# First batch row peeled out of each engine's loop, with a helper that leaves out semaphore waits whose count is a known zero

A Trainium2 kernel in raw Bass, reviewed for correctness before it was run.

## The reference

~~~python
import numpy as np
import jax
import jax.numpy as jnp
def _softmax(x, axis=-1):
    return jax.nn.softmax(x, axis=axis)
def _gelu(x):
    return jax.nn.gelu(x, approximate=True)
def _silu(x):
    return jax.nn.silu(x)
def _sigmoid(x):
    return jax.nn.sigmoid(x)
def _layernorm(x, axis=-1, eps=1e-05):
    m = jnp.mean(x, axis=axis, keepdims=True)
    v = jnp.var(x, axis=axis, keepdims=True)
    return (x - m) / jnp.sqrt(v + eps)
def _scatter_add(tgt, idx, src, axis=0):
    return tgt.at[idx].add(src)
def _segment_sum(src, seg, n):
    return jax.ops.segment_sum(src, seg, n)
kernel_name = 'mk_adaln_d1_jaxref_r4_0bc225'
def setup_inputs(seed: int=0):
    np.random.seed(seed)
    _w = jnp.asarray
    def _L0_attn_setup():
        import jax, jax.numpy as jnp
        import numpy as np
        D_MODEL = 256
        N_HEAD = 8
        D_X = 64
        EPS = 1e-06
        key = jax.random.key(seed)
        ks = jax.random.split(key, 7)
        B, L = (4, 2048)
        x = jax.random.normal(ks[0], (B, L, D_MODEL), dtype=jnp.float32)
        s_qkv = 1.0 / np.sqrt(D_MODEL)
        w_qkv = jax.random.uniform(ks[1], (D_MODEL, 3 * N_HEAD * D_X), dtype=jnp.float32, minval=-s_qkv, maxval=s_qkv)
        b_qkv = jax.random.uniform(ks[2], (3 * N_HEAD * D_X,), dtype=jnp.float32, minval=-s_qkv, maxval=s_qkv)
        s_fc = 1.0 / np.sqrt(N_HEAD * D_X)
        w_fc = jax.random.uniform(ks[3], (N_HEAD * D_X, D_MODEL), dtype=jnp.float32, minval=-s_fc, maxval=s_fc)
        b_fc = jax.random.uniform(ks[4], (D_MODEL,), dtype=jnp.float32, minval=-s_fc, maxval=s_fc)
        gamma = jnp.ones((D_MODEL,), dtype=jnp.float32)
        beta = jnp.zeros((D_MODEL,), dtype=jnp.float32)
        return {'x': x, 'w_qkv': w_qkv, 'b_qkv': b_qkv, 'w_fc': w_fc, 'b_fc': b_fc, 'gamma': gamma, 'beta': beta}
    _L0_attn_in = _L0_attn_setup()
    def _L0_ffn_setup():
        import jax, jax.numpy as jnp
        import numpy as np
        DIM = 256
        def _reference_tuple_inner(x, W_r, W_k, W_v, mu_r, mu_k):
            B, T, C = x.shape
            x_prev = jnp.concatenate([jnp.zeros((B, 1, C), x.dtype), x[:, :-1, :]], axis=1)
            xr = mu_r * x + (1.0 - mu_r) * x_prev
            xk = mu_k * x + (1.0 - mu_k) * x_prev
            r = jax.nn.sigmoid(jnp.einsum('btc,dc->btd', xr, W_r))
            k = jnp.einsum('btc,dc->btd', xk, W_k)
            k_act = jnp.square(jax.nn.relu(k))
            out = r * jnp.einsum('btc,dc->btd', k_act, W_v)
            new_state = x[:, -1, :]
            return (out, new_state)
        key = jax.random.key(seed)
        ks = jax.random.split(key, 6)
        B, T, C = (8, 512, DIM)
        x = jax.random.normal(ks[0], (B, T, C), dtype=jnp.float32)
        s = 1.0 / np.sqrt(C)
        W_r = jax.random.uniform(ks[1], (C, C), jnp.float32, -s, s)
        W_k = jax.random.uniform(ks[2], (C, C), jnp.float32, -s, s)
        W_v = jax.random.uniform(ks[3], (C, C), jnp.float32, -s, s)
        mu_r = jax.random.uniform(ks[4], (C,), jnp.float32)
        mu_k = jax.random.uniform(ks[5], (C,), jnp.float32)
        return {'x': x, 'W_r': W_r, 'W_k': W_k, 'W_v': W_v, 'mu_r': mu_r, 'mu_k': mu_k}
    _L0_ffn_in = _L0_ffn_setup()
    _L0_c = _w((lambda *s: np.random.randn(*s).astype(np.float32) * 0.05)(8, 256))
    _L0_wmod = _w((lambda *s: np.random.randn(*s).astype(np.float32) * 0.05)(256, 6 * 256) * 256 ** (-0.5))
    _d = {'L0_attn_x': _L0_attn_in['x'], 'L0_attn_w_qkv': _L0_attn_in['w_qkv'], 'L0_attn_b_qkv': _L0_attn_in['b_qkv'], 'L0_attn_w_fc': _L0_attn_in['w_fc'], 'L0_attn_b_fc': _L0_attn_in['b_fc'], 'L0_attn_gamma': _L0_attn_in['gamma'], 'L0_attn_beta': _L0_attn_in['beta'], 'L0_ffn_W_r': _L0_ffn_in['W_r'], 'L0_ffn_W_k': _L0_ffn_in['W_k'], 'L0_ffn_W_v': _L0_ffn_in['W_v'], 'L0_ffn_mu_r': _L0_ffn_in['mu_r'], 'L0_ffn_mu_k': _L0_ffn_in['mu_k'], 'L0_c': _L0_c, 'L0_wmod': _L0_wmod}
    _x0 = _d['L0_attn_x']
    _d['L0_attn_x'] = jax.random.normal(jax.random.fold_in(jax.random.key(seed), 1), (8, 2048, 256), dtype=_x0.dtype)
    del _x0
    return _d
def reference(L0_attn_x, L0_attn_w_qkv, L0_attn_b_qkv, L0_attn_w_fc, L0_attn_b_fc, L0_attn_gamma, L0_attn_beta, L0_ffn_W_r, L0_ffn_W_k, L0_ffn_W_v, L0_ffn_mu_r, L0_ffn_mu_k, L0_c, L0_wmod):
    def _L0_attn_ref(x, w_qkv, b_qkv, w_fc, b_fc, gamma, beta):
        import jax, jax.numpy as jnp
        import numpy as np
        D_MODEL = 256
        N_HEAD = 8
        D_X = 64
        EPS = 1e-06
        B, L, D = x.shape
        H, dx = (N_HEAD, D_X)
        qkv = x @ w_qkv + b_qkv
        q, k, v = jnp.split(qkv, 3, axis=-1)
        q = q.reshape(B, L, H, dx).transpose(0, 2, 1, 3)
        k = k.reshape(B, L, H, dx).transpose(0, 2, 1, 3)
        v = v.reshape(B, L, H, dx).transpose(0, 2, 1, 3)
        scores = jnp.einsum('bhld,bhle->bhde', q, k) / jnp.sqrt(jnp.asarray(dx, x.dtype))
        attn = jax.nn.softmax(scores, axis=-1)
        out = jnp.einsum('bhld,bhde->bhle', v, attn)
        out = out.transpose(0, 2, 1, 3).reshape(B, L, H * dx)
        out = out @ w_fc + b_fc
        out = out + x
        mu = jnp.mean(out, axis=-1, keepdims=True)
        var = jnp.mean(jnp.square(out - mu), axis=-1, keepdims=True)
        out = (out - mu) * jax.lax.rsqrt(var + EPS) * gamma + beta
        return out
    def _L0_ffn_ref(x, W_r, W_k, W_v, mu_r, mu_k):
        import jax, jax.numpy as jnp
        import numpy as np
        DIM = 256
        def _reference_tuple_inner(x, W_r, W_k, W_v, mu_r, mu_k):
            B, T, C = x.shape
            x_prev = jnp.concatenate([jnp.zeros((B, 1, C), x.dtype), x[:, :-1, :]], axis=1)
            xr = mu_r * x + (1.0 - mu_r) * x_prev
            xk = mu_k * x + (1.0 - mu_k) * x_prev
            r = jax.nn.sigmoid(jnp.einsum('btc,dc->btd', xr, W_r))
            k = jnp.einsum('btc,dc->btd', xk, W_k)
            k_act = jnp.square(jax.nn.relu(k))
            out = r * jnp.einsum('btc,dc->btd', k_act, W_v)
            new_state = x[:, -1, :]
            return (out, new_state)
        return _reference_tuple_inner(x, W_r, W_k, W_v, mu_r, mu_k)[0]
    x = L0_attn_x
    mod = (_silu(L0_c) @ L0_wmod).reshape(L0_c.shape[0], 6, 1, -1)
    sa, ca, ga, sb, cb, gb = (mod[:, 0], mod[:, 1], mod[:, 2], mod[:, 3], mod[:, 4], mod[:, 5])
    ga = (2 * (ga >= 0) - 1) * jnp.maximum(jnp.abs(ga), 0.25)
    gb = (2 * (gb >= 0) - 1) * jnp.maximum(jnp.abs(gb), 0.25)
    h = _layernorm(x, axis=-1) * (1 + ca) + sa
    x = x + ga * _L0_attn_ref(h, L0_attn_w_qkv, L0_attn_b_qkv, L0_attn_w_fc, L0_attn_b_fc, L0_attn_gamma, L0_attn_beta)
    h = _layernorm(x, axis=-1) * (1 + cb) + sb
    x = x + gb * _L0_ffn_ref(h, L0_ffn_W_r, L0_ffn_W_k, L0_ffn_W_v, L0_ffn_mu_r, L0_ffn_mu_k)
    return x
_drawn_inputs = setup_inputs
def setup_inputs(seed=0):
    import zlib
    import numpy as np
    out = dict(_drawn_inputs(seed))
    spreads = {'L0_attn_gamma': (1.0, 0.2), 'L0_attn_beta': (0.0, 0.362)}
    factors = {'L0_attn_b_qkv': 5.515,
     'L0_attn_b_fc': 8.0,
     'L0_ffn_W_r': 8.0,
     'L0_ffn_W_k': 3.093,
     'L0_ffn_W_v': 2.83,
     'L0_ffn_mu_r': 8.0,
     'L0_ffn_mu_k': 5.086}
    for name, (base, spread) in spreads.items():
        noise = np.random.default_rng([zlib.crc32(name.encode()), seed]).standard_normal(out[name].shape)
        drawn = base * np.exp(spread * noise) if base else spread * noise
        out[name] = jnp.asarray(drawn.astype(out[name].dtype))
    for name, factor in factors.items():
        out[name] = (out[name] * factor).astype(out[name].dtype)
    return out
~~~

## The kernel before

This version passed the check below.

Parts that the change does not touch are left out, as marked.

~~~python
from contextlib import ExitStack
import concourse.bass as bass
from concourse import mybir
F32 = mybir.dt.float32
ALU = mybir.AluOpType
ACT = mybir.ActivationFunctionType
AX = mybir.AxisListType.X
P = 128
def adaln_block(nc, x, w_qkv, b_qkv, w_fc, b_fc, gamma, beta, w_r, w_k, w_v, mu_r, mu_k, c, wmod, out):
    B, L, D = x.shape
    HD = w_fc.shape[0]
    DX = 64
    H = HD // DX
    KD = D // P
    NP = H // 2
    CT = 512
    CH = L // CT
    NT = CT // P
    LAST = D - 1
    QK = 2 * HD
    SM_SCALE = float(DX) ** -0.5
    EPS_LN, EPS_ATT = 1e-5, 1e-6
# ... lines 23 to 25 left out
    with ExitStack() as ctx:
        def sb(name, shape):
            return ctx.enter_context(nc.sbuf_tensor(name, shape, F32))
        def bank(name):
            return ctx.enter_context(nc.psum_tensor(name, [P, 512], F32))
        def sem(name):
            return ctx.enter_context(nc.semaphore(name))
# ... lines 33 to 54 left out
        scratch = nc.dram_tensor("row_scratch", [B, 4 * D + QK + D], F32)
# ... lines 56 to 83 left out
        sq_junk = ctx.enter_context(nc.sbuf_tensor("sq_junk", [P, NT, D], mybir.dt.bfloat16))
# ... lines 85 to 102 left out
        NR = 5 * D + QK
# ... lines 104 to 149 left out
        m_done = sem("m_done")
        m_ready = sem("m_ready")
        x_loaded = [sem(f"x_loaded{j}") for j in range(CH)]
        st_a_done = sem("st_a_done")
# ... lines 154 to 161 left out
        ve_o_done = sem("ve_o_done")
        rs_o_ready = sem("rs_o_ready")
        t_done = sem("t_done")
        x2_ready = sem("x2_ready")
        st_2_done = sem("st_2_done")
        ag_2_step = sem("ag_2_step")
        rs_2_ready = sem("rs_2_ready")
        z2_ready = sem("z2_ready")
        z2_turned = sem("z2_turned")
        h2_ready = sem("h2_ready")
        dif_done = sem("dif_done")
        xk_ready = sem("xk_ready")
        xr_ready = sem("xr_ready")
        k_done = sem("k_done")
        k_pos_ready = sem("k_pos_ready")
        k_act_ready = sem("k_act_ready")
        r_done = sem("r_done")
        th_ready = sem("th_ready")
        o_done = sem("o_done")
        ro_ready = sem("ro_ready")
        y_ready = sem("y_ready")
        y_stored = [sem(f"y_stored{s}") for s in range(2)]
        block = ctx.enter_context(nc.Block())
        @block.sync
        def _(sp):
            def load_x(b, j):
                sp.dma_start(x_in[:, j], x_v[b, j]).then_inc(x_loaded[j], 16)
            def load_rows(b):
                src = scratch[b, 0:4 * D].partition_broadcast(P)
                sp.dma_start(rows[:].rearrange("p r d -> p (r d)"), src).then_inc(rows_loaded, 16)
                sp.dma_start(wqk_aug[P - 1:P, KD - 1, :], scratch[b, 4 * D:4 * D + QK].unsqueeze(0)).then_inc(edge_loaded, 16)
                sp.dma_start(res[P - 1:P, KD - 1, :], scratch[b, 4 * D + QK:5 * D + QK].unsqueeze(0)).then_inc(edge_loaded, 16)
            def next_x(b, j):
                sp.wait_ge(z_ready, CH * (b - 1) + j + 1)
                sp.wait_ge(xb_ready, CH * (b - 1) + j + 1)
                load_x(b, j)
            def next_rows(b):
                sp.wait_ge(xb_ready, CH * b)
                sp.wait_ge(now_ready, b)
                sp.wait_ge(m_ready, b)
                load_rows(b)
            def store_y(b, j):
                sp.wait_ge(y_ready, CH * b + j + 1)
                sp.dma_start(out_v[b, j], y[:, j % 2]).then_inc(y_stored[j % 2], 16)
            sp.dma_start(c_sb, c).then_inc(c_loaded, 16)
            sp.dma_start(wmod_sb, wmod.rearrange("(k p) n -> p k n", p=P)).then_inc(wmod_loaded, 16)
            for j in range(CH):
                load_x(0, j)
            sp.dma_start(w_ffn[:, 0], w_r.rearrange("(k p) n -> p k n", p=P)).then_inc(ffn_loaded, 16)
            sp.dma_start(w_ffn[:, 1], w_k.rearrange("(k p) n -> p k n", p=P)).then_inc(ffn_loaded, 16)
            sp.dma_start(w_ffn[:, 2], w_v.rearrange("(k p) n -> p k n", p=P)).then_inc(ffn_loaded, 16)
            sp.wait_ge(row8_ready, 1)
            sp.dma_start(scratch[:, :], row8).then_inc(row8_stored, 16)
            sp.wait_ge(row8_stored, 16)
            load_rows(0)
            for j in range(CH):
                next_x(1, j)
            with sp.Fori(0, B - 2) as b:
                next_rows(b + 1)
                next_x(b + 2, 0)
                next_x(b + 2, 1)
                store_y(b, 0)
                next_x(b + 2, 2)
                next_x(b + 2, 3)
                for j in range(1, CH):
                    store_y(b, j)
            next_rows(B - 1)
            for b in (B - 2, B - 1):
                for j in range(CH):
                    store_y(b, j)
            for s in range(2):
                sp.wait_ge(y_stored[s], 16 * B * CH // 2)
        @block.gpsimd
        def _(pool):
            def build_constants():
                nc.gpsimd.memset(ident[:], 0.0).then_inc(pool_step, 1)
                nc.gpsimd.memset(ident_c[:], -1.0 / D).then_inc(pool_step, 1)
                nc.gpsimd.memset(last_c[:], -1.0 / D).then_inc(pool_step, 1)
                pool.wait_ge(pool_step, 3)
                nc.gpsimd.affine_select(out=ident[:], in_=ident[:], compare_op=ALU.not_equal, fill=1.0, base=0,
                                        pattern=[[-1, P]], channel_multiplier=1).then_inc(ident_ready, 1)
                nc.gpsimd.affine_select(out=ident_c[:], in_=ident_c[:], compare_op=ALU.not_equal, fill=1.0 - 1.0 / D,
                                        base=0, pattern=[[P, KD], [-1, D]], channel_multiplier=1).then_inc(const_ready, 1)
                nc.gpsimd.memset(last_c[:, LAST:D], 1.0 - 1.0 / D).then_inc(const_ready, 1)
                nc.gpsimd.memset(half[:], 0.5).then_inc(const_ready, 1)
                nc.gpsimd.memset(quarter[:], 0.25).then_inc(const_ready, 1)
                nc.gpsimd.memset(eps_att[:], EPS_ATT).then_inc(const_ready, 1)
                nc.gpsimd.memset(neg_half[:], -0.5).then_inc(const_ready, 1)
                nc.gpsimd.memset(attn[:], 0.0).then_inc(const_ready, 1)
                nc.gpsimd.memset(h2t[:, :, 0:1], 0.0).then_inc(const_ready, 1)
                nc.gpsimd.memset(z[:, :, :, LAST:D], 1.0).then_inc(const_ready, 1)
                pool.wait_ge(const_ready, 9)
            def layernorm_factors(i, st, ag, st_done, ag_step, ready, eps):
                pool.wait_ge(st_done, i + 1)
                nc.gpsimd.tensor_tensor(ag[:, 0], st[:, :, 1], st[:, :, 4], ALU.add)
                nc.gpsimd.tensor_tensor(ag[:, 1], st[:, :, 1], st[:, :, 4], ALU.subtract)
                nc.gpsimd.tensor_tensor(ag[:, 2], st[:, :, 2], st[:, :, 5], ALU.add).then_inc(ag_step, 1)
                pool.wait_ge(ag_step, 4 * i + 1)
                nc.gpsimd.tensor_tensor(ag[:, 3], ag[:, 0], half[:], ALU.mult)
                nc.gpsimd.tensor_tensor(ag[:, 4], ag[:, 1], ag[:, 1], ALU.mult)
                nc.gpsimd.tensor_scalar(ag[:, 5], ag[:, 2], 1.0 / D, eps, ALU.mult, ALU.add).then_inc(ag_step, 1)
                pool.wait_ge(ag_step, 4 * i + 2)
                nc.gpsimd.tensor_tensor(ag[:, 4], ag[:, 4], quarter[:], ALU.mult).then_inc(ag_step, 1)
                pool.wait_ge(ag_step, 4 * i + 3)
                nc.gpsimd.tensor_tensor(ag[:, 6], ag[:, 4], ag[:, 5], ALU.add).then_inc(ag_step, 1)
                pool.wait_ge(ag_step, 4 * i + 4)
                nc.gpsimd.tensor_tensor(ag[:, 7], ag[:, 6], neg_half[:], ALU.pow).then_inc(ready, 1)
            def rstd_a(b, j):
                layernorm_factors(CH * b + j, st_a[:, j], ag_a[:, j], st_a_done, ag_a_step, rs_a_ready, EPS_LN)
            def rstd_2(b, j):
                layernorm_factors(CH * b + j, st_2[:, j % 2], ag_2[:, j % 2], st_2_done, ag_2_step, rs_2_ready, EPS_LN)
            def rstd_o(b, j):
                i, s = CH * b + j, j % 2
                pool.wait_ge(ssq_ready, i + 1)
                nc.gpsimd.tensor_tensor(ve_o[:, s], ssq[:, s], eps_att[:], ALU.add).then_inc(ve_o_done, 1)
                pool.wait_ge(ve_o_done, i + 1)
                nc.gpsimd.tensor_tensor(rs_o[:, s], ve_o[:, s], neg_half[:], ALU.pow).then_inc(rs_o_ready, 1)
            def make_xb(b, j, first=False):
                pool.wait_ge(x_loaded[j], 16 * (b + 1))
                pool.wait_ge(rows_loaded, 16 * (b + 1))
                if not first:
                    pool.wait_ge(x2_ready, CH * (b - 1) + j + 1)
                nc.gpsimd.tensor_tensor(xb[:, j], x_in[:, j], rows[:, 2].unsqueeze(1).to_broadcast([P, NT, D]),
                                        ALU.add).then_inc(xb_ready, 1)
            def prep_wv(b):
                pool.wait_ge(rows_loaded, 16 * (b + 1))
                pool.wait_ge(m_ready, b)
                nc.gpsimd.tensor_tensor(wv_mod[:], wv_t[:], rows[:, 0].unsqueeze(1).to_broadcast([P, NP, D]),
                                        ALU.mult).then_inc(wv_step, 1)
                pool.wait_ge(wv_step, b + 1)
                nc.gpsimd.tensor_tensor(wv_aug[:, :, 0:LAST], wv_mod[:, :, 0:LAST],
                                        wv_mod[:, :, LAST:D].to_broadcast([P, NP, LAST]), ALU.subtract)
                nc.gpsimd.tensor_copy(wv_aug[:, :, LAST], vb_col[:, :, b]).then_inc(wv_ready, 1)
            def square_k(b, j):
                i = CH * b + j
                pool.wait_ge(k_pos_ready, 2 * i + 2)
                nc.gpsimd.tensor_tensor(k_act[:], k_act[:], k_act[:], ALU.mult).then_inc(k_act_ready, 1)
            def add_y(b, j):
                i, s = CH * b + j, j % 2
                pool.wait_ge(ro_ready, 2 * i + 2)
                nc.gpsimd.tensor_tensor(y[:, s], y[:, s], x2[:, j], ALU.add).then_inc(y_ready, 1)
            def row_steps(b, last):
                n = b + 1
                if not last:
                    rstd_a(n, 0)
                    rstd_a(n, 1)
                rstd_o(b, 0)
                if not last:
                    make_xb(n, 0)
# ... lines 311 to 322 left out
                if not last:
                    make_xb(n, 2)
                rstd_2(b, 2)
                add_y(b, 0)
                square_k(b, 1)
                rstd_o(b, 3)
                if not last:
                    make_xb(n, 3)
                rstd_2(b, 3)
                add_y(b, 1)
                square_k(b, 2)
                add_y(b, 2)
                square_k(b, 3)
                add_y(b, 3)
            build_constants()
            for j in range(CH):
                rstd_a(0, j)
            pool.wait_ge(w_copied, 5)
            pool.wait_ge(vb_ready, 1)
            prep_wv(0)
            for j in range(CH):
                make_xb(0, j, first=True)
            with pool.Fori(0, B - 1) as b:
                row_steps(b, False)
            row_steps(B - 1, True)
        @block.scalar
        def _(act):
            def load_weights():
                act.dma_start(wqkv_sb[:], w_qkv.rearrange("(k p) n -> p k n", p=P)).then_inc(wqkv_loaded, 16)
                act.dma_start(bqk8, b_qkv[0:QK].partition_broadcast(B)).then_inc(small_loaded, 16)
                act.dma_start(gamma8, gamma.partition_broadcast(B)).then_inc(small_loaded, 16)
                act.dma_start(beta8, beta.partition_broadcast(B)).then_inc(small_loaded, 16)
                act.dma_start(bfc8, b_fc.partition_broadcast(B)).then_inc(small_loaded, 16)
                act.dma_start(wqk_last[:], w_qkv[LAST, 0:QK].partition_broadcast(P)).then_inc(small_loaded, 16)
                with nc.allow_non_contiguous_dma(reason="three short vectors onto partitions"):
                    act.dma_start(bv_col[:], b_qkv[QK:3 * HD].rearrange("(n p) -> p n", p=P)).then_inc(small_loaded, 16)
                    act.dma_start(mu_col[:, 0], mu_r.rearrange("(k p) -> p k", p=P)).then_inc(small_loaded, 16)
                    act.dma_start(mu_col[:, 1], mu_k.rearrange("(k p) -> p k", p=P)).then_inc(small_loaded, 16)
                act.dma_start(wfc_c[:], w_fc.rearrange("(n p) d -> p n d", p=P)).then_inc(wfc_loaded, 16)
            def setup():
                act.wait_ge(c_turned, 1)
                nc.scalar.activation(th_c[:], work[0][:, 0:KD * B], ACT.Tanh, scale=0.5).then_inc(c_tanh, 1)
                for n, (dst, src) in enumerate([
                        (wv_t[:, 0:2], gram), (wv_t[:, 2:4], att[0]),
                        (w_ffn_t[:, 0], work[0]), (w_ffn_t[:, 1], work[1]), (w_ffn_t[:, 2], work[2])]):
                    act.wait_ge(w_turned, n + 1)
                    nc.scalar.activation(dst.rearrange("p a d -> p (a d)"), src[:], ACT.Copy).then_inc(w_copied, 1)
            def copy_z_t(b, j):
                i = CH * b + j
                for h in range(KD):
                    act.wait_ge(z_turned, 2 * i + h + 1)
                    nc.scalar.activation(z_t[:, j, h], tr[h][:], ACT.Copy).then_inc(z_t_ready, 1)
            def copy_gram(b):
                act.wait_ge(gram_done, b + 1)
                nc.scalar.activation(g_sb[:].rearrange("p k d -> p (k d)"), gram[:], ACT.Copy).then_inc(g_ready, 1)
            def copy_gq(b):
                for m in range(KD):
                    act.wait_ge(gq_done, 2 * b + m + 1)
                    nc.scalar.activation(gq[:, m], work[1 + m][:], ACT.Copy).then_inc(gq_ready, 1)
            def exps(b):
                act.wait_ge(s_dif_ready, b + 1)
                nc.scalar.activation(s_exp[:], s_dif[:], ACT.Exp, scale=SM_SCALE).then_inc(exp_done, 1)
            def copy_pv(b):
                for g in range(2):
                    act.wait_ge(pv_done, 2 * b + g + 1)
                    nc.scalar.activation(pv_t[:, 2 * g:2 * g + 2].rearrange("p n d -> p (n d)"), work[1 + g][:],
                                         ACT.Copy).then_inc(pv_ready, 1)
            def squares(b, j):
                i, s = CH * b + j, j % 2
                for t in range(NT):
                    if t % 2 == 0:
                        act.wait_ge(att_done, 2 * i + t // 2 + 1)
                    sq = nc.scalar.activation(sq_junk[:, t], att[t // 2][:, (t % 2) * D:(t % 2 + 1) * D], ACT.Square,
                                              scale=float(D) ** -0.5, accum_out=ssq[:, s, t:t + 1])
                sq.then_inc(ssq_ready, 1)
            def copy_h2(b, j):
                i = CH * b + j
                for h in range(KD):
                    act.wait_ge(z2_turned, 2 * i + h + 1)
                    nc.scalar.activation(h2t[:, h, 1 + j * CT:1 + (j + 1) * CT], tr[h][:], ACT.Identity,
                                         bias=mod_now[:, h:h + 1], scale=mod_now[:, 2 + h:3 + h]).then_inc(h2_ready, 1)
            def relu_k(b, j):
                i = CH * b + j
                for h in range(KD):
                    act.wait_ge(k_done, 2 * i + h + 1)
                    nc.scalar.activation(k_act[:, h], work[h][:], ACT.Relu).then_inc(k_pos_ready, 1)
            def tanh_r(b, j):
                i = CH * b + j
                for q in range(2):
                    act.wait_ge(r_done, 2 * i + q + 1)
                    nc.scalar.activation(th_r[:, 2 * q:2 * q + 2].rearrange("p t d -> p (t d)"), work[2 - 2 * q][:],
                                         ACT.Tanh, scale=0.5).then_inc(th_ready, 1)
            def row_steps(b, last):
                n = b + 1
                for j in range(CH):
# ... lines 418 to 422 left out
                        if j == CH - 1:
                            copy_gram(n)
                    if j:
                        relu_k(b, j - 1)
                        tanh_r(b, j - 1)
                if not last:
                    copy_gq(n)
                copy_h2(b, CH - 1)
                if not last:
                    exps(n)
                relu_k(b, CH - 1)
                tanh_r(b, CH - 1)
                if not last:
                    copy_pv(n)
            load_weights()
            setup()
            for j in range(CH):
                copy_z_t(0, j)
            copy_gram(0)
            copy_gq(0)
            exps(0)
            copy_pv(0)
            with act.Fori(0, B - 1) as b:
                row_steps(b, False)
            row_steps(B - 1, True)
        @block.vector
        def _(dve):
            def setup():
                dve.wait_ge(c_tanh, 1)
                nc.vector.scalar_tensor_tensor(silu_u[:], th_c[:], 1.0, work[0][:, 0:KD * B], ALU.add,
                                               ALU.mult).then_inc(row8_step, 1)
                dve.wait_ge(row8_step, 1)
                nc.vector.tensor_scalar(silu[:], silu_u[:], 0.5, None, ALU.mult).then_inc(silu_ready, 1)
                dve.wait_ge(mod_done, 1)
                flat = mod_col[:].rearrange("p m b -> p (m b)")
                w = KD * B
                for m, add in enumerate((0.0, 1.0, 0.0, 1.0)):
                    ins = nc.vector.tensor_scalar(flat[:, m * w:(m + 1) * w], att[0][:, m * w:(m + 1) * w], add, None, ALU.add)
                ins.then_inc(mod_col_ready, 1)
                dve.wait_ge(small_loaded, 16 * 8)
                nc.vector.tensor_scalar(row8[:, 0:D], work[0][0:B, D:2 * D], 1.0, None, ALU.add)
                steps = 1
                for n, src in enumerate((work[1][0:B, 0:D], work[2][0:B, D:2 * D])):
                    size, sign = tmp8[:, 2 * n], tmp8[:, 2 * n + 1]
                    nc.vector.tensor_scalar(sign, src, -1.0, None, ALU.mult).then_inc(row8_step, 1)
# ... lines 468 to 498 left out
                nc.vector.tensor_scalar(fc_mean[:], fc_mean[:], 1.0 / D, None, ALU.mult).then_inc(fc_step, 1)
                dve.wait_ge(fc_step, 2)
                for p in range(NP):
                    ins = nc.vector.tensor_scalar(wfc_c[:, p], wfc_c[:, p], fc_mean[:, p:p + 1], None, ALU.subtract)
                ins.then_inc(fc_ready, 1)
            def stats_a(b, j):
                i = CH * b + j
                dve.wait_ge(x_loaded[j], 16 * (b + 1))
                for t in range(NT):
                    ins = nc.vector.bn_stats(st_a[:, j, t], x_in[:, j, t])
                ins.then_inc(st_a_done, 1)
            def make_z(b, j, first=False):
                i = CH * b + j
                dve.wait_ge(rs_a_ready, i + 1)
                if not (first and j < 2):
                    dve.wait_ge(z_turned, 2 * (i - 2) + 2)
                for t in range(NT):
                    ins = nc.vector.tensor_scalar(z[:, j % 2, t, 0:LAST], x_in[:, j, t, 0:LAST], ag_a[:, j, 3, t:t + 1],
                                                  ag_a[:, j, 7, t:t + 1], ALU.subtract, ALU.mult)
                ins.then_inc(z_ready, 1)
            def make_x2(b, j):
                i, s = CH * b + j, j % 2
                dve.wait_ge(xr_ready, i)
                dve.wait_ge(rs_o_ready, i + 1)
                for t in range(NT):
                    ins = nc.vector.scalar_tensor_tensor(t_buf[:, t], att[t // 2][:, (t % 2) * D:(t % 2 + 1) * D],
                                                         rs_o[:, s, t:t + 1], g_row[:], ALU.mult, ALU.mult)
                ins.then_inc(t_done, 1)
                dve.wait_ge(t_done, i + 1)
                dve.wait_ge(xb_ready, i + 1)
                nc.vector.tensor_tensor(x2[:, j], t_buf[:], xb[:, j], ALU.add).then_inc(x2_ready, 1)
            def stats_2(b, j):
                i, s = CH * b + j, j % 2
                dve.wait_ge(x2_ready, i + 1)
                for t in range(NT):
                    ins = nc.vector.bn_stats(st_2[:, s, t], x2[:, j, t])
                ins.then_inc(st_2_done, 1)
            def make_z2(b, j):
                i, s = CH * b + j, j % 2
                dve.wait_ge(rs_2_ready, i + 1)
                for t in range(NT):
                    ins = nc.vector.tensor_scalar(z2[:, t], x2[:, j, t], ag_2[:, s, 3, t:t + 1], ag_2[:, s, 7, t:t + 1],
                                                  ALU.subtract, ALU.mult)
                ins.then_inc(z2_ready, 1)
            def mix(b, j):
                i = CH * b + j
                dve.wait_ge(h2_ready, 2 * i + 2)
                prev = h2t[:, :, j * CT:(j + 1) * CT]
                nc.vector.tensor_tensor(dif, h2t[:, :, 1 + j * CT:1 + (j + 1) * CT], prev, ALU.subtract).then_inc(dif_done, 1)
                dve.wait_ge(dif_done, i + 1)
                for n, (dst, ready) in enumerate(((xk, xk_ready), (xr, xr_ready))):
                    for h in range(KD):
                        ins = nc.vector.scalar_tensor_tensor(dst[:, h], dif[:, h], mu_col[:, 1 - n, h:h + 1], prev[:, h],
                                                             ALU.mult, ALU.add)
                    ins.then_inc(ready, 1)
            def gate_o(b, j, banks):
                i, s = CH * b + j, j % 2
                dve.wait_ge(y_stored[s], 16 * (2 * b + j // 2))
                dve.wait_ge(th_ready, 2 * i + 2)
                for q in range(2):
                    dve.wait_ge(o_done, 2 * i + q + 1)
                    nc.vector.scalar_tensor_tensor(y[:, s, 2 * q:2 * q + 2].rearrange("p t d -> p (t d)"),
                                                   th_r[:, 2 * q:2 * q + 2].rearrange("p t d -> p (t d)"), 1.0,
                                                   work[banks[q]][:], ALU.add, ALU.mult).then_inc(ro_ready, 1)
            def take_rows(b):
                nc.vector.tensor_copy(g_row[:], rows[:, 1])
                nc.vector.tensor_copy(mod_now[:], mod_col[:, 4:8, b])
                nc.vector.tensor_tensor(wvf[:], w_ffn_t[:, 2], rows[:, 3].unsqueeze(1).to_broadcast([P, KD, D]),
                                        ALU.mult).then_inc(now_ready, 1)
                dve.wait_ge(now_ready, b + 1)
            def prep_qk(b):
                dve.wait_ge(rows_loaded, 16 * (b + 1))
                nc.vector.tensor_scalar(neg_d[:], rows[:, 0, LAST:D], -1.0, None, ALU.mult).then_inc(prep_step, 1)
                nc.vector.tensor_copy(d_now[:], mod_col[:, 2:4, b]).then_inc(prep_step, 1)
                dve.wait_ge(prep_step, 4 * b + 2)
                nc.vector.tensor_scalar(wqk_l[:], wqk_last[:], neg_d[:], None, ALU.mult).then_inc(prep_step, 1)
                for k in range(KD):
                    ins = nc.vector.tensor_scalar(res_d[:, k], ident_c[:, k], d_now[:, k:k + 1], None, ALU.mult)
                ins.then_inc(prep_step, 1)
                dve.wait_ge(prep_step, 4 * b + 4)
# ... lines 579 to 609 left out
            def make_m(b):
                dve.wait_ge(m_done, b + 1)
                dve.wait_ge(edge_loaded, 32 * (b + 1))
                nc.vector.tensor_tensor(m_sb[:].rearrange("p k d -> p (k d)"), work[2][:],
                                        res[:].rearrange("p k d -> p (k d)"), ALU.add).then_inc(m_ready, 1)
            def row_steps(b, last):
                n = b + 1
                take_rows(b)
# ... lines 618 to 653 left out
                gate_o(b, 2, (1, 2))
                if not last:
                    softmax_norm(n)
                gate_o(b, 3, (0, 1))
                if not last:
                    make_m(n)
            setup()
            dve.wait_ge(const_ready, 9)
            dve.wait_ge(wqkv_loaded, 16)
            dve.wait_ge(w_copied, 5)
            stats_a(0, 0)
            stats_a(0, 1)
            make_z(0, 0, first=True)
            stats_a(0, 2)
            make_z(0, 1, first=True)
            stats_a(0, 3)
            prep_qk(0)
            make_z(0, 2, first=True)
            make_z(0, 3, first=True)
            softmax_dif(0)
            softmax_norm(0)
            make_m(0)
            with dve.Fori(0, B - 1) as b:
                row_steps(b, False)
            row_steps(B - 1, True)
        @block.tensor
        def _(pe):
            mm = nc.tensor.matmul
            def setup():
                pe.wait_ge(ident_ready, 1)
                pe.wait_ge(c_loaded, 16)
                for k in range(KD):
                    ins = nc.tensor.transpose(work[0][:, k * B:(k + 1) * B], c_sb[:, k * P:(k + 1) * P], ident[0:B, 0:B])
                ins.then_inc(c_turned, 1)
                pe.wait_ge(silu_ready, 1)
                pe.wait_ge(wmod_loaded, 16)
                for n in range(3):
                    for k in range(KD):
                        mm(work[n][0:B, :], silu[:, k * B:(k + 1) * B], wmod_sb[:, k, n * 512:(n + 1) * 512],
                           start=(k == 0), stop=(k == KD - 1))
                for n, m in enumerate((0, 1, 2, 3, 6, 7, 8, 9)):
                    for k in range(KD):
                        ins = mm(att[0][:, n * B:(n + 1) * B], wmod_sb[:, k, m * P:(m + 1) * P], silu[:, k * B:(k + 1) * B],
                                 start=(k == 0), stop=(k == KD - 1))
                ins.then_inc(mod_done, 1)
# ... lines 699 to 718 left out
                for n in range(3):
                    for ch in range(KD):
                        for dh in range(KD):
                            ins = nc.tensor.transpose(work[n][:, ch * D + dh * P:ch * D + (dh + 1) * P],
                                                      w_ffn[:, n, dh, ch * P:(ch + 1) * P], ident[:])
                    ins.then_inc(w_turned, 1)
            def gram_and_turn(b, j, first=False):
                i = CH * b + j
                pe.wait_ge(z_ready, i + 1)
                if j == 0 and not first:
                    pe.wait_ge(g_ready, b)
                for t in range(NT):
                    for k in range(KD):
                        ins = mm(gram[:, k * D:(k + 1) * D], z[:, j % 2, t, k * P:(k + 1) * P], z[:, j % 2, t, :],
                                 start=(j == 0 and t == 0 and k == 0), stop=(j == CH - 1 and t == NT - 1),
                                 skip_group_check=True)
                if j == CH - 1:
                    ins.then_inc(gram_done, 1)
                if first:
                    if j:
                        pe.wait_ge(z_t_ready, 2 * j)
                else:
                    pe.wait_ge(h2_ready, 2 * (CH * (b - 1) + j))
                for h in range(KD):
                    for t in range(NT):
                        ins = nc.tensor.transpose(tr[h][:, t * P:(t + 1) * P], z[:, j % 2, t, h * P:(h + 1) * P], ident[:])
                    ins.then_inc(z_turned, 1)
            def attention(b, j):
                i = CH * b + j
                pe.wait_ge(m_ready, b + 1)
                pe.wait_ge(z_t_ready, 2 * i + 2)
                pe.wait_ge(t_done, i)
                for q in range(2):
                    for t in (2 * q, 2 * q + 1):
                        for k in range(KD):
                            ins = mm(att[q][:, (t % 2) * D:(t % 2 + 1) * D], z_t[:, j, k, t * P:(t + 1) * P], m_sb[:, k],
                                     start=(k == 0), stop=(k == KD - 1))
                    ins.then_inc(att_done, 1)
            def turn_z2(b, j, last):
                i = CH * b + j
                pe.wait_ge(z2_ready, i + 1)
                if not last:
                    pe.wait_ge(z_t_ready, 2 * (i + CH) + 2)
                else:
                    pe.wait_ge(h2_ready, 2 * i)
                for h in range(KD):
                    for t in range(NT):
                        ins = nc.tensor.transpose(tr[h][:, t * P:(t + 1) * P], z2[:, t, h * P:(h + 1) * P], ident[:])
                    ins.then_inc(z2_turned, 1)
            def ffn_in(b, j, last):
                i = CH * b + j
                pe.wait_ge(xk_ready, i + 1)
                pe.wait_ge(th_ready, 2 * i)
                if j == 0:
                    pe.wait_ge(ro_ready, 2 * i)
                if j == CH - 1 and not last:
                    pe.wait_ge(s_dif_ready, b + 2)
                for dh in range(KD):
                    if dh == 1 and j:
                        pe.wait_ge(ro_ready, 2 * i - 1)
                    for ch in range(KD):
                        ins = mm(work[dh][:], w_ffn_t[:, 1, ch, dh * P:(dh + 1) * P], xk[:, ch], start=(ch == 0), stop=(ch == KD - 1))
                    ins.then_inc(k_done, 1)
                pe.wait_ge(xr_ready, i + 1)
                for q in range(2):
                    if q == 0:
                        pe.wait_ge(ro_ready, 2 * i)
                    else:
                        pe.wait_ge(k_pos_ready, 2 * i + 1)
                    for t in (2 * q, 2 * q + 1):
                        for ch in range(KD):
                            ins = mm(work[2 - 2 * q][:, (t % 2) * D:(t % 2 + 1) * D], xr[:, ch, t * P:(t + 1) * P],
                                     w_ffn_t[:, 0, ch], start=(ch == 0), stop=(ch == KD - 1))
                    ins.then_inc(r_done, 1)
            def ffn_out(b, j, banks, last):
                i = CH * b + j
                pe.wait_ge(now_ready, b + 1)
                pe.wait_ge(k_act_ready, i + 1)
                pe.wait_ge(th_ready, 2 * i + 2)
                if j == CH - 1 and not last:
                    pe.wait_ge(pv_ready, 2 * (b + 1) + 1)
                for q in range(2):
                    for t in (2 * q, 2 * q + 1):
                        for ch in range(KD):
                            ins = mm(work[banks[q]][:, (t % 2) * D:(t % 2 + 1) * D], k_act[:, ch, t * P:(t + 1) * P], wvf[:, ch],
                                     start=(ch == 0), stop=(ch == KD - 1))
                    ins.then_inc(o_done, 1)
            def gram_q(b, first=False):
                pe.wait_ge(g_ready, b + 1)
                pe.wait_ge(qk_ready, b + 1)
                pe.wait_ge(edge_loaded, 32 * (b + 1))
                if not first:
                    i = CH * (b - 1) + 2
                    pe.wait_ge(k_pos_ready, 2 * i + 2)
                    pe.wait_ge(th_ready, 2 * i + 1)
                for m in range(KD):
                    for k in range(KD):
                        ins = mm(work[1 + m][:], g_sb[:, k, m * P:(m + 1) * P], wqk_aug[:, k, 0:HD], start=(k == 0), stop=(k == KD - 1))
                    ins.then_inc(gq_done, 1)
            def scores(b, first=False):
                pe.wait_ge(gq_ready, 2 * b + 2)
                if not first:
                    pe.wait_ge(th_ready, 2 * (CH * (b - 1) + 2) + 2)
                for p in range(NP):
                    for m in range(KD):
                        ins = mm(work[0][:, p * P:(p + 1) * P], gq[:, m, p * P:(p + 1) * P], wqk_aug[:, m, HD + p * P:HD + (p + 1) * P],
                                 start=(m == 0), stop=(m == KD - 1))
                ins.then_inc(score_done, 1)
            def wv_attn(b, first=False):
                pe.wait_ge(attn_ready, b + 1)
                pe.wait_ge(wv_ready, b + 1)
                if not first:
                    i = CH * (b - 1) + 3
                    pe.wait_ge(k_pos_ready, 2 * i + 2)
                    pe.wait_ge(th_ready, 2 * i + 1)
                for p in range(NP):
                    ins = mm(work[1 + p // 2][:, (p % 2) * D:(p % 2 + 1) * D], attn[:, p], wv_aug[:, p], start=True, stop=True)
                    if p % 2:
                        ins.then_inc(pv_done, 1)
            def make_m(b):
# ... lines 839 to 842 left out
                ins.then_inc(m_done, 1)
            def row_steps(b, last):
                n = b + 1
                for j in range(CH):
# ... lines 847 to 854 left out
                        ffn_in(b, j - 1, last)
                if not last:
                    gram_q(n)
                turn_z2(b, CH - 1, last)
                if not last:
                    scores(n)
                ffn_out(b, CH - 2, (1, 2), last)
                ffn_in(b, CH - 1, last)
                if not last:
                    wv_attn(n)
                ffn_out(b, CH - 1, (0, 1), last)
                if not last:
                    make_m(n)
            setup()
            pe.wait_ge(w_copied, 5)
            for j in range(CH):
                gram_and_turn(0, j, first=True)
            gram_q(0, first=True)
            scores(0, first=True)
            wv_attn(0, first=True)
            pe.wait_ge(fc_ready, 1)
            make_m(0)
            with pe.Fori(0, B - 1) as b:
                row_steps(b, False)
            row_steps(B - 1, True)
_INS = ['L0_attn_x', 'L0_attn_w_qkv', 'L0_attn_b_qkv', 'L0_attn_w_fc', 'L0_attn_b_fc', 'L0_attn_gamma', 'L0_attn_beta',
        'L0_ffn_W_r', 'L0_ffn_W_k', 'L0_ffn_W_v', 'L0_ffn_mu_r', 'L0_ffn_mu_k', 'L0_c', 'L0_wmod']
def kernel(**inputs):
    import numpy as _np
    import concourse.bacc as _bacc
    from concourse import mybir as _mybir
    from concourse.bass_utils import run_bass_kernel_spmd as _run
    nc = _bacc.Bacc("TRN2", target_bir_lowering=False, num_devices=1)
    arrays, args = {}, []
    for name in _INS:
        a = _np.ascontiguousarray(inputs[name])
        arrays[f"in_{name}_dram"] = a
        args.append(nc.dram_tensor(f"in_{name}_dram", a.shape, _mybir.dt.from_np(a.dtype), kind="ExternalInput").ap())
    shape = arrays["in_L0_attn_x_dram"].shape
    args.append(nc.dram_tensor("out_0_dram", shape, _mybir.dt.float32, kind="ExternalOutput").ap())
    adaln_block(nc, *args)
    r = _run(nc, [arrays], core_ids=[0])
    return r.results[0]["out_0_dram"]
~~~

## The change

Each engine's steady-state row loop now starts at row 1, and row 0 is emitted as straight-line code with a Python integer for the row index. For that row, waits such as `t_done >= 0` or `y_stored >= 0` are known when the kernel is built to be met already, so `wait_past` leaves them out. Sync gets its own `row_steps` function so that the same body serves the peeled row and the loop. The order of work, the buffers and the arithmetic are meant to stay as they were.

~~~diff
--- before.py
+++ after.py
@@ -180,8 +180,11 @@
         o_done = sem("o_done")
         ro_ready = sem("ro_ready")
         y_ready = sem("y_ready")
         y_stored = [sem(f"y_stored{s}") for s in range(2)]
+        def wait_past(eng, semaphore, count):
+            if not isinstance(count, int) or count > 0:
+                eng.wait_ge(semaphore, count)
         block = ctx.enter_context(nc.Block())
         @block.sync
         def _(sp):
             def load_x(b, j):
@@ -202,8 +205,17 @@
                 load_rows(b)
             def store_y(b, j):
                 sp.wait_ge(y_ready, CH * b + j + 1)
                 sp.dma_start(out_v[b, j], y[:, j % 2]).then_inc(y_stored[j % 2], 16)
+            def row_steps(b):
+                next_rows(b + 1)
+                next_x(b + 2, 0)
+                next_x(b + 2, 1)
+                store_y(b, 0)
+                next_x(b + 2, 2)
+                next_x(b + 2, 3)
+                for j in range(1, CH):
+                    store_y(b, j)
             sp.dma_start(c_sb, c).then_inc(c_loaded, 16)
             sp.dma_start(wmod_sb, wmod.rearrange("(k p) n -> p k n", p=P)).then_inc(wmod_loaded, 16)
             for j in range(CH):
                 load_x(0, j)
@@ -215,17 +227,11 @@
             sp.wait_ge(row8_stored, 16)
             load_rows(0)
             for j in range(CH):
                 next_x(1, j)
-            with sp.Fori(0, B - 2) as b:
-                next_rows(b + 1)
-                next_x(b + 2, 0)
-                next_x(b + 2, 1)
-                store_y(b, 0)
-                next_x(b + 2, 2)
-                next_x(b + 2, 3)
-                for j in range(1, CH):
-                    store_y(b, j)
+            row_steps(0)
+            with sp.Fori(1, B - 2) as b:
+                row_steps(b)
             next_rows(B - 1)
             for b in (B - 2, B - 1):
                 for j in range(CH):
                     store_y(b, j)
@@ -284,9 +290,9 @@
                 nc.gpsimd.tensor_tensor(xb[:, j], x_in[:, j], rows[:, 2].unsqueeze(1).to_broadcast([P, NT, D]),
                                         ALU.add).then_inc(xb_ready, 1)
             def prep_wv(b):
                 pool.wait_ge(rows_loaded, 16 * (b + 1))
-                pool.wait_ge(m_ready, b)
+                wait_past(pool, m_ready, b)
                 nc.gpsimd.tensor_tensor(wv_mod[:], wv_t[:], rows[:, 0].unsqueeze(1).to_broadcast([P, NP, D]),
                                         ALU.mult).then_inc(wv_step, 1)
                 pool.wait_ge(wv_step, b + 1)
                 nc.gpsimd.tensor_tensor(wv_aug[:, :, 0:LAST], wv_mod[:, :, 0:LAST],
@@ -341,9 +347,10 @@
             pool.wait_ge(vb_ready, 1)
             prep_wv(0)
             for j in range(CH):
                 make_xb(0, j, first=True)
-            with pool.Fori(0, B - 1) as b:
+            row_steps(0, False)
+            with pool.Fori(1, B - 1) as b:
                 row_steps(b, False)
             row_steps(B - 1, True)
         @block.scalar
         def _(act):
@@ -441,9 +448,10 @@
             copy_gram(0)
             copy_gq(0)
             exps(0)
             copy_pv(0)
-            with act.Fori(0, B - 1) as b:
+            row_steps(0, False)
+            with act.Fori(1, B - 1) as b:
                 row_steps(b, False)
             row_steps(B - 1, True)
         @block.vector
         def _(dve):
@@ -517,9 +525,9 @@
                                                   ag_a[:, j, 7, t:t + 1], ALU.subtract, ALU.mult)
                 ins.then_inc(z_ready, 1)
             def make_x2(b, j):
                 i, s = CH * b + j, j % 2
-                dve.wait_ge(xr_ready, i)
+                wait_past(dve, xr_ready, i)
                 dve.wait_ge(rs_o_ready, i + 1)
                 for t in range(NT):
                     ins = nc.vector.scalar_tensor_tensor(t_buf[:, t], att[t // 2][:, (t % 2) * D:(t % 2 + 1) * D],
                                                          rs_o[:, s, t:t + 1], g_row[:], ALU.mult, ALU.mult)
@@ -552,9 +560,9 @@
                                                              ALU.mult, ALU.add)
                     ins.then_inc(ready, 1)
             def gate_o(b, j, banks):
                 i, s = CH * b + j, j % 2
-                dve.wait_ge(y_stored[s], 16 * (2 * b + j // 2))
+                wait_past(dve, y_stored[s], 16 * (2 * b + j // 2))
                 dve.wait_ge(th_ready, 2 * i + 2)
                 for q in range(2):
                     dve.wait_ge(o_done, 2 * i + q + 1)
                     nc.vector.scalar_tensor_tensor(y[:, s, 2 * q:2 * q + 2].rearrange("p t d -> p (t d)"),
@@ -672,9 +680,10 @@
             make_z(0, 3, first=True)
             softmax_dif(0)
             softmax_norm(0)
             make_m(0)
-            with dve.Fori(0, B - 1) as b:
+            row_steps(0, False)
+            with dve.Fori(1, B - 1) as b:
                 row_steps(b, False)
             row_steps(B - 1, True)
         @block.tensor
         def _(pe):
@@ -737,18 +746,18 @@
                 if first:
                     if j:
                         pe.wait_ge(z_t_ready, 2 * j)
                 else:
-                    pe.wait_ge(h2_ready, 2 * (CH * (b - 1) + j))
+                    wait_past(pe, h2_ready, 2 * (CH * (b - 1) + j))
                 for h in range(KD):
                     for t in range(NT):
                         ins = nc.tensor.transpose(tr[h][:, t * P:(t + 1) * P], z[:, j % 2, t, h * P:(h + 1) * P], ident[:])
                     ins.then_inc(z_turned, 1)
             def attention(b, j):
                 i = CH * b + j
                 pe.wait_ge(m_ready, b + 1)
                 pe.wait_ge(z_t_ready, 2 * i + 2)
-                pe.wait_ge(t_done, i)
+                wait_past(pe, t_done, i)
                 for q in range(2):
                     for t in (2 * q, 2 * q + 1):
                         for k in range(KD):
                             ins = mm(att[q][:, (t % 2) * D:(t % 2 + 1) * D], z_t[:, j, k, t * P:(t + 1) * P], m_sb[:, k],
@@ -759,19 +768,19 @@
                 pe.wait_ge(z2_ready, i + 1)
                 if not last:
                     pe.wait_ge(z_t_ready, 2 * (i + CH) + 2)
                 else:
-                    pe.wait_ge(h2_ready, 2 * i)
+                    wait_past(pe, h2_ready, 2 * i)
                 for h in range(KD):
                     for t in range(NT):
                         ins = nc.tensor.transpose(tr[h][:, t * P:(t + 1) * P], z2[:, t, h * P:(h + 1) * P], ident[:])
                     ins.then_inc(z2_turned, 1)
             def ffn_in(b, j, last):
                 i = CH * b + j
                 pe.wait_ge(xk_ready, i + 1)
-                pe.wait_ge(th_ready, 2 * i)
+                wait_past(pe, th_ready, 2 * i)
                 if j == 0:
-                    pe.wait_ge(ro_ready, 2 * i)
+                    wait_past(pe, ro_ready, 2 * i)
                 if j == CH - 1 and not last:
                     pe.wait_ge(s_dif_ready, b + 2)
                 for dh in range(KD):
                     if dh == 1 and j:
@@ -781,9 +790,9 @@
                     ins.then_inc(k_done, 1)
                 pe.wait_ge(xr_ready, i + 1)
                 for q in range(2):
                     if q == 0:
-                        pe.wait_ge(ro_ready, 2 * i)
+                        wait_past(pe, ro_ready, 2 * i)
                     else:
                         pe.wait_ge(k_pos_ready, 2 * i + 1)
                     for t in (2 * q, 2 * q + 1):
                         for ch in range(KD):
@@ -873,9 +882,10 @@
             scores(0, first=True)
             wv_attn(0, first=True)
             pe.wait_ge(fc_ready, 1)
             make_m(0)
-            with pe.Fori(0, B - 1) as b:
+            row_steps(0, False)
+            with pe.Fori(1, B - 1) as b:
                 row_steps(b, False)
             row_steps(B - 1, True)
 _INS = ['L0_attn_x', 'L0_attn_w_qkv', 'L0_attn_b_qkv', 'L0_attn_w_fc', 'L0_attn_b_fc', 'L0_attn_gamma', 'L0_attn_beta',
         'L0_ffn_W_r', 'L0_ffn_W_k', 'L0_ffn_W_v', 'L0_ffn_mu_r', 'L0_ffn_mu_k', 'L0_c', 'L0_wmod']
~~~

## The check

The check is the build for the chip, then a run in the instruction-level simulator with its race detector on. The run must end, and the outputs must be finite and agree with the reference within bounds. The ways it can end:

A. it passes
B. a data race: two accesses to the same memory (SBUF, PSUM or DRAM) that nothing orders, a PSUM bank conflict among them
C. a semaphore race: a wait that different increments can meet, or an increment or clear that is not ordered with a wait and can change what the wait sees
D. deadlock or hang: instructions wait on each other for ever, whether the build finds the cycle, the simulator stops, or the run times out
E. NaN or inf turns up in an output or on the way
F. wrong values: finite, but they differ from the reference by more than the check allows
G. a read of memory that was never written or still holds another tile's data, or an access out of bounds
H. the build refuses the kernel: no space, an operand or instruction that the hardware rules do not allow, or a check of the builder such as low-precision accumulation
I. the chip stops the program with an error

## The review, before the run

**Trip counts (B = 8, CH = 4).**
- Pool, scalar, vector and tensor ran `Fori(0, 7)` and then row 7. They now run row 0, `Fori(1, 7)` for rows 1 to 6, and then row 7.
- Sync ran `Fori(0, 6)`, then `next_rows(7)` and the stores of rows 6 and 7. It now runs row 0 and `Fori(1, 6)` for rows 1 to 5, with the same tail.
- Its row 0 issues `next_rows(1)`, `next_x(2, j)` and the stores of row 0 in the old order. Row 5 still loads x for row 7.
- All five engines were shifted together, so every semaphore gets the same increments in the same order.
- This relies on the second argument of `Fori` being an end bound, as the old calls followed by row B - 1 suggest.

**`wait_past`.** A wait is dropped only when `isinstance(count, int)` holds and the count is not positive. Inside `Fori` the count is an expression of the loop value, so the wait is always emitted. The dropped cases are:
- `prep_wv(0)`: `m_ready` 0. Its loop calls have b at least 1.
- `make_x2(0, 0)`: `xr_ready` with i = 0. For j = 1 the count is 1 and the wait stays.
- `gate_o(0, 0)` and `gate_o(0, 1)`: 16 * (0 + 0). For j = 2 and 3 the count is 16 and stays, which guards the reuse of `y[:, s]`.
- `gram_and_turn(1, 0)` called from row 0: `h2_ready` 2 * (4 * 0 + 0) = 0. For j = 1 it is 2.
- `attention(0, 0)`: `t_done` 0.
- `ffn_in(0, 0)`: `th_ready` 0, and `ro_ready` 0 twice.

A semaphore that starts at zero meets each of these at once, so none ordered anything before.

**Buffers at those places.**
- `att[0]` and `att[1]` are written by `attention(0, 0)` after `m_ready` 1. Setup's use of `att[0]` is closed by `pe.wait_ge(w_copied, 5)` and, on vector, by program order before `m_ready`.
- `tr` in `gram_and_turn(1, 0)`: the last prologue transposes are copied out by scalar before `z_t_ready` reaches 8. `attention(0, j)` waits only for `2 * i + 2`, so the doubtful point is who orders the next transposes. Part of tensor's `row_steps` is not shown. Whatever orders it was not the zero wait, and the old version passed with the same order.
- `work` banks in `ffn_in(0, 0)`: the prologue's last users are `scores(0)` and `make_m(0)`, read by vector before `m_ready`, and `wv_attn(0)`, read through `pv_ready`. Row 0 reaches `ffn_in` only after `attention`, which waits for `m_ready` 1.

**Integer row index in the body.**
- `row_steps(7, True)` already used integers for the row's own steps. `prep_qk(0)`, `prep_wv(0)`, `softmax_dif(0)`, `copy_gram(0)` and the other prologue calls did so for the next row's steps.
- Slices such as `mod_col[:, 4:8, b]`, `vb_col[:, :, b]` and `out_v[b, j]` therefore have the same shapes.
- The visible unguarded counts at row 0 are positive: `x2_ready` j + 1, `z_turned` 6 at least, `g_ready` 1, `ro_ready` 2i - 1 only when j is nonzero, and `next_rows(1)` waits for 4, 1 and 1.
- A plain integer zero was accepted before too, since `prep_wv(0)` waited for `m_ready` 0.

**Races between copies.** The peeled row 0 and row 1 in the loop are different instructions for the same buffers. The same waits order them, and the old kernel already had such seams between prologue and loop and between loop and last row.

**Other checks.** No semaphore, buffer or arithmetic is added. `wait_past` is defined before the block functions use it, and sync's `row_steps` only calls functions defined above it. The streams grow by one row, which adds no SBUF or PSUM use.

The least trusted place is the omitted part of each `row_steps`, where an integer row 0 could meet a count that was never constant before.

A 94%, B 2%, C 1%, D 1%, E 0%, F 0.5%, G 0.5%, H 1%, I 0%.

Forecast: A

## The result

The version passed the check.

## Which parts matter

Each of these was run through the same check:

- the change without its part at lines 556 to 741 (from `dve.wait_ge(y_stored[s], 16 * (2 * b + j // 2))`) of the kernel before: passed the check
- the change without its part at lines 771 to 877 (from `pe.wait_ge(th_ready, 2 * i)`) of the kernel before: passed the check

## Why

The change moves row 0 out of each loop and leaves out waits that were already met. The instructions that touch memory keep their order on every engine.

**Trip counts.** With B = 8, vector now emits row 0, `dve.Fori(1, B - 1)` for rows 1 to 6, and then `row_steps(B - 1, True)`. Pool, scalar and tensor do the same. Sync emits row 0 and `sp.Fori(1, B - 2)` for rows 1 to 5, then its old tail. Each `y_stored[s]` gets 16 stores, or 256, which is what `sp.wait_ge(y_stored[s], 16 * B * CH // 2)` asks for. Sync's bound has to stay `B - 2`: with `B - 1`, the trip b = 6 would call `next_x(8, 0)`, a row that does not exist, and store row 6 twice.

**The guard.** `if not isinstance(count, int) or count > 0` drops a wait only for a plain integer that is zero or less. A `wait_ge` of 0 can hold nothing back, so dropping it removes no ordering. With `count > 1` the wait `t_done` 1 of `attention(0, 1)` would go. The other waits in `attention` are met by then, so nothing in it would keep tensor from writing `att` while `make_x2(0, 0)` still reads it; whether a wait in the part of `row_steps` that is not printed would is not shown.

**Output slots.** `gate_o(0, 0)` and `gate_o(0, 1)` come before any store from their slots of `y`, so their count is 0. `gate_o(0, 2)` asks for 16, a positive integer, and keeps its wait.

**`tr` banks.** When row 0 turns the first chunk of row 1, the dropped `h2_ready` wait is for 0 and ordered nothing. The readers of the prologue's transposes are `copy_z_t(0, j)` on scalar. Scalar runs `copy_gram(0)` after them, and its `g_ready` is awaited in tensor's prologue by `pe.wait_ge(g_ready, b + 1)` in `gram_q(0, first=True)`. ScalarE's queue is strictly first in, first out (the Trainium skill, "PSUM — Partial Sum Buffer"), so the copies out of `tr` are behind that wait.

**`work` banks in `ffn_in(0, 0)`.** The dropped waits are `th_ready` 0 and `ro_ready` 0. `pe.wait_ge(xk_ready, i + 1)` stays. Vector's `mix(0, 0)` raises `xk_ready` after its prologue reads, among them `make_m(0)` and `softmax_dif(0)`, whose body is not printed. It also waits for `h2_ready`, which scalar raises after `copy_pv(0)`. So the prologue's readers of `work` are done.

**The partial runs.** Without the part at lines 556 to 741, vector still loops from row 0 and the `y_stored` and `h2_ready` waits are plain. Tensor is still peeled, so it emits `pe.wait_ge(h2_ready, 0)` for row 0. That passed. Without the part at lines 771 to 877, tensor loops from row 0 with the `ffn_in` waits plain, while the other engines are peeled. That passed too. So neither peeling vector or tensor along with the other engines nor dropping these zero waits is needed for a pass.

**Not settled.** Leaving out the sync, pool or scalar parts, or the guards on `xr_ready` and `t_done`, by themselves was not run. No run gives a time, so any gain is not shown.

## On a chip

The pass does not show how the engines' real timing falls on the chip, where a PSUM bank and quadrant touched by two engines at once raises an error and can return wrong data (the Trainium skill, "PSUM — Partial Sum Buffer"). The waits with positive counts that guard the banks are unchanged in the printed code, so the change gives no new reason to expect such a collision. The effect of the longer straight-line code on run time is not run.

## The review in hindsight

The forecast was right. The deciding step was the list of dropped waits at row 0 with each count worked out to 0, and the remark that such a wait orders nothing.

Two reasons were weaker than they should be. The review says "All five engines were shifted together, so every semaphore gets the same increments in the same order." The conclusion holds, but not for that reason. Each engine's own stream keeps its order, and the runs with vector or tensor left unpeeled passed.

For the `tr` banks it wrote that "the doubtful point is who orders the next transposes" and fell back on the old version's pass. The printed prologue answers it: `gram_q(0, first=True)` waits for `g_ready` 1, which scalar raises after all four `copy_z_t(0, j)`.

## What to carry to other kernels

When a loop's first trip is peeled, check per engine that prologue, loop and tail together still cover each row once, and follow the loads that run rows ahead to the last index. When a helper drops waits, work out each count that becomes a constant: a wait for zero can go, a wait for one is real. For every buffer whose zero wait is dropped, name the earlier positive wait that protects its first reuse, or show that nothing used it before. In this kernel, peeling vector or tensor along with the others was not needed: two runs with one engine still looping from row 0 passed.
